# A change to a kernel

A Trainium2 kernel in Tile. Each change is traced through the code before it is run; then its result is given, and at the end why.

## The inputs

From the reference program:

~~~python
kernel_name = 'mk_seq_preln_d1_jaxref_r4_48d2ce'
~~~

The reference program's inputs, by name, type and shape:

~~~text
L0_attn_x: float32 [4, 2048, 256]
L0_attn_ln_w: float32 [256]
L0_attn_ln_b: float32 [256]
L0_attn_W_in: float32 [256, 1024]
L0_attn_conv_w: float32 [512, 1, 4]
L0_attn_conv_b: float32 [512]
L0_attn_W_xproj: float32 [512, 144]
L0_attn_W_dt: float32 [16, 512]
L0_attn_b_dt: float32 [512]
L0_attn_A_log: float32 [512, 64]
L0_attn_D: float32 [512]
L0_attn_W_out: float32 [512, 256]
L0_ffn_w_gate: int32 [768, 256]
L0_ffn_w_up: int32 [768, 256]
L0_ffn_w_down: int32 [256, 768]
~~~

## The kernel

This version passes the check below.

~~~python
import numpy as np
from contextlib import ExitStack
import concourse.bass as bass
import concourse.tile as tile
import concourse.bacc as _bacc
from concourse import mybir
from concourse.bass_utils import run_bass_kernel_spmd
from concourse.masks import make_identity
from concourse._compat import with_exitstack
F32 = mybir.dt.float32
BF16 = mybir.dt.bfloat16
I32 = mybir.dt.int32
AF = mybir.ActivationFunctionType
ALU = mybir.AluOpType
PSUM = bass.MemoryType.PSUM
DRAM = bass.MemoryType.DRAM
P = 128
T = 512
DM = 256
DI = 512
NS = 64
HID = 768
EPS = 1e-5
NSLOT = 6
EXP_LN = "natural_log_exp_and_others"
DVE_PAIRS = 3
LA = 2
C_AT = [0, 0] + [round(64 * k / 15) for k in range(1, 16)] + [64] * 16
EVAC_AT = [10, 18]
EXT_AT = 20
LOAD_AT = 15
RATE = 450
def layout_constants():
    sel = np.zeros((96, 16, 128), np.float32)
    for s in range(3):
        for d in range(2):
            for p in range(16):
                sel[s * 32 + d * 16 + p, p, d * 64 : (d + 1) * 64] = 1.0
    ext = np.zeros((128, 8, 32), np.float32)
    perm = np.zeros((128, 128), np.float32)
    for cg in range(4):
        for i in range(2):
            for t in range(8):
                for d in range(2):
                    c = (t % 2) * 16 + d * 8 + cg * 2 + i
                    ext[cg * 32 + i * 16 + 2 * t + d, t, c] = 1.0
                    perm[(t // 2) * 32 + c, d * 64 + (cg * 2 + i) * 8 + t] = 1.0
    return sel, ext, perm
@with_exitstack
def mamba_ffn_kernel(
    ctx: ExitStack,
    tc: tile.TileContext,
    x, ln_w, ln_b, W_in, conv_w, conv_b, W_xproj, W_dt, b_dt, A_log, Dp, W_out,
    w_gate, w_up, w_down, sel, ext, perm, out,
):
    nc = tc.nc
    B, L, _ = x.shape
    NQ = L // T
    ctx.enter_context(tc.manual_schedule())
    cp = ctx.enter_context(tc.tile_pool(name="cp", bufs=1))
    wk = ctx.enter_context(tc.tile_pool(name="wk", bufs=1))
    pd = ctx.enter_context(tc.tile_pool(name="pd", bufs=2, space=PSUM))
    pe = ctx.enter_context(tc.tile_pool(name="pe", bufs=3, space=PSUM))
    pc = ctx.enter_context(tc.tile_pool(name="pc", bufs=2, space=PSUM))
    px = ctx.enter_context(tc.tile_pool(name="px", bufs=1, space=PSUM))
    dr = ctx.enter_context(tc.tile_pool(name="dr", bufs=2, space=DRAM))
    held = [0]
    def done():
        held[0] -= 1
    def dense_ps(name):
        held[0] += 1
        return pd.tile([P, T], F32, tag="dense", name=name)
    def w8(name):
        return wk.tile([P, 4, T], F32, tag="w8", name=name, bufs=2)
    def w4(name):
        return wk.tile([P, 2, T], F32, tag="w4", name=name, bufs=3)
    def w2(name):
        return wk.tile([P, T], F32, tag="w2", name=name, bufs=4)
    def w1(name):
        return wk.tile([P, T], BF16, tag="w1", name=name, bufs=3)
    def small(name, n):
        return wk.tile([P, n], F32, tag="sm%d" % n, name=name, bufs=4)
    nc.scalar.preload_act_table_set(EXP_LN)
    ident = cp.tile([P, P], F32, tag="ident", name="ident")
    make_identity(nc, ident)
    eps = cp.tile([P, 1], F32, tag="eps", name="eps")
    nc.vector.memset(eps, EPS)
    ring = cp.tile([P, NSLOT, 8, T], F32, tag="ring", name="ring")
    win = cp.tile([P, 2, 2 * DI], F32, tag="win", name="win")
    nc.sync.dma_start(win, W_in.rearrange("(k p) n -> p k n", p=P))
    wx = cp.tile([P, 4, 16], F32, tag="wx", name="wx")
    wxp = cp.tile([P, 4, 32], F32, tag="wxp", name="wxp")
    wbc = cp.tile([P, 4, 128], F32, tag="wbc", name="wbc")
    wxv = W_xproj.rearrange("(k p) n -> p k n", p=P)
    nc.sync.dma_start(wx, wxv[:, :, 0:16])
    nc.sync.dma_start(wbc, wxv[:, :, 16:144])
    nc.vector.memset(wxp, 0.0)
    nc.vector.tensor_copy(wxp[:, :, 0:16], wx)
    wdt = cp.tile([P, DI], F32, tag="wdt", name="wdt")
    nc.vector.memset(wdt, 0.0)
    for k in range(4):
        nc.sync.dma_start(wdt[32 * k : 32 * k + 16, :], W_dt)
    wout = cp.tile([P, 4, DM], F32, tag="wout", name="wout")
    nc.sync.dma_start(wout, W_out.rearrange("(k p) n -> p k n", p=P))
    cw = cp.tile([P, 4, 4], F32, tag="cw", name="cw")
    nc.sync.dma_start(cw, conv_w.rearrange("(k p) o t -> p k (o t)", p=P))
    cb = cp.tile([P, 4], F32, tag="cb", name="cb")
    nc.sync.dma_start(cb, conv_b.rearrange("(k p) -> p k", p=P))
    bdt = cp.tile([P, 4], F32, tag="bdt", name="bdt")
    nc.sync.dma_start(bdt, b_dt.rearrange("(k p) -> p k", p=P))
    dd = cp.tile([P, 4], F32, tag="dd", name="dd")
    nc.sync.dma_start(dd, Dp.rearrange("(k p) -> p k", p=P))
    lnw = cp.tile([P, 2], F32, tag="lnw", name="lnw")
    nc.sync.dma_start(lnw, ln_w.rearrange("(k p) -> p k", p=P))
    lnb = cp.tile([P, 2], F32, tag="lnb", name="lnb")
    nc.sync.dma_start(lnb, ln_b.rearrange("(k p) -> p k", p=P))
    selb = cp.tile([96, 16, P], BF16, tag="selb", name="selb")
    sv = sel.rearrange("k p m -> k (p m)")
    for h in range(4):
        st = w2("selst%d" % h)
        nc.sync.dma_start(st[0:96, :], sv[:, h * T : (h + 1) * T])
        nc.vector.tensor_copy(
            selb.rearrange("k p m -> k (p m)")[:, h * T : (h + 1) * T], st[0:96, :]
        )
    exs = cp.tile([P, 8, 32], F32, tag="exs", name="exs")
    nc.sync.dma_start(exs, ext)
    prm = cp.tile([P, P], F32, tag="prm", name="prm")
    nc.sync.dma_start(prm, perm)
    a2 = cp.tile([P, 2, P], F32, tag="a2", name="a2")
    al = w2("al")[:, 0:256]
    alv = al.rearrange("p (d j n) -> p j d n", d=2, j=2)
    nc.sync.dma_start(
        al.rearrange("p (k n) -> p k n", k=4), A_log.rearrange("(k p) n -> p k n", p=P)
    )
    al2 = w2("al2")[:, 0:256]
    al2v = al2.rearrange("p (j d n) -> p j d n", d=2, j=2)
    nc.vector.tensor_copy(al2v, alv)
    pa = dense_ps("pa")
    for j in range(2):
        nc.tensor.transpose(pa[:, j * P : (j + 1) * P], al2[:, j * P : (j + 1) * P], ident)
    a2f = a2.rearrange("p j n -> p (j n)")
    nc.scalar.activation(a2f, pa[:, 0:256], AF.Exp)
    nc.vector.tensor_scalar(a2f, a2f, -1.0, None, ALU.mult)
    wgu = cp.tile([P, 2, 2 * HID], F32, tag="wgu", name="wgu")
    wd = cp.tile([P, 6, DM], F32, tag="wd", name="wd")
    for m, src in enumerate((w_gate, w_up)):
        for k in range(6):
            ti = wk.tile([P, DM], I32, tag="w2", name="wi%d_%d" % (m, k), bufs=4)
            nc.sync.dma_start(ti, src[k * P : (k + 1) * P, :])
            tf = w2("wf%d_%d" % (m, k))[:, 0:DM]
            nc.vector.tensor_scalar(tf, ti, 1.0 / 127.0, None, ALU.mult)
            pw = dense_ps("pw%d_%d" % (m, k))
            for c in range(2):
                nc.tensor.transpose(
                    pw[:, c * P : (c + 1) * P], tf[:, c * P : (c + 1) * P], ident
                )
            nc.scalar.copy(
                wgu[:, :, m * HID + k * P : m * HID + (k + 1) * P],
                pw[:, 0:256].rearrange("p (c m) -> p c m", c=2),
            )
    for c in range(2):
        for k3 in range(3):
            ti = wk.tile([P, DM], I32, tag="w2", name="wdi%d_%d" % (c, k3), bufs=4)
            nc.sync.dma_start(
                ti, w_down[c * P : (c + 1) * P, k3 * DM : (k3 + 1) * DM]
            )
            tf = w2("wdf%d_%d" % (c, k3))[:, 0:DM]
            nc.vector.tensor_scalar(tf, ti, 1.0 / 127.0, None, ALU.mult)
            pw = dense_ps("pwd%d_%d" % (c, k3))
            for j in range(2):
                nc.tensor.transpose(
                    pw[:, j * P : (j + 1) * P], tf[:, j * P : (j + 1) * P], ident
                )
            nc.scalar.copy(
                wd[:, k3 * 2 : k3 * 2 + 2, c * P : (c + 1) * P],
                pw[:, 0:256].rearrange("p (j m) -> p j m", j=2),
            )
    cz = cp.tile([P, 64, 32], F32, tag="cz", name="cz")
    nc.vector.memset(cz.rearrange("p a b -> p (a b)"), 0.0)
    carry = cp.tile([P, 256], F32, tag="carry", name="carry")
    ctail = cp.tile([P, 4, 3], F32, tag="ctail", name="ctail")
    def layer_stats(src, name):
        mv = wk.tile([P, 4, 2], F32, tag="mv", name="mv" + name, bufs=2)
        for s in range(4):
            st = wk.tile([P, 6], F32, tag="bst", name="st%s%d" % (name, s), bufs=4)
            nc.vector.bn_stats(st, src[:, s, :])
            nc.vector.bn_aggr(mv[:, s, :], st)
            if s == 1:
                yield
        return mv
    def layer_scale(mv, name):
        ve = small("ve" + name, 4)
        nc.vector.tensor_scalar(ve, mv[:, :, 1], EPS, None, ALU.add)
        rs = small("rs" + name, 4)
        nc.scalar.activation(rs, ve, AF.Ln)
        nc.scalar.activation(rs, rs, AF.Exp, scale=-0.5)
        yield
        t = small("nt" + name, 4)
        nc.vector.tensor_tensor(t, rs, rs, ALU.mult)
        nc.vector.scalar_tensor_tensor(t, t, -0.5, ve, ALU.mult, ALU.mult)
        nc.vector.scalar_tensor_tensor(rs, t, 1.5, rs, ALU.add, ALU.mult)
        nm = small("nm" + name, 4)
        nc.vector.scalar_tensor_tensor(nm, mv[:, :, 0], -1.0, rs, ALU.mult, ALU.mult)
        return rs, nm
    def as_tok(t):
        return t.rearrange("p a t -> p (a t)").rearrange("p (s c) -> p s c", s=4)
    def normalise(dst, src, sc):
        rs, nm = sc
        for s in range(4):
            nc.scalar.activation(
                dst[:, s, :], src[:, s, :], AF.Identity, bias=nm[:, s : s + 1], scale=rs[:, s : s + 1]
            )
            if s == 1:
                yield
        yield
    def stream(jobs):
        pend = None
        for mms, ev in jobs:
            ps = None
            for f, cost in mms:
                ps = f(ps)
                if pend:
                    pend[0](pend[1])
                    done()
                    pend = None
                yield cost
            pend = (ev, ps)
        pend[0](pend[1])
        done()
        yield
    def transposes(src, c, name):
        def f(ps):
            ps = dense_ps("pt%s_%d" % (name, c))
            for s in range(4):
                nc.tensor.transpose(ps[:, s * P : (s + 1) * P], src[:, s, c * P : (c + 1) * P], ident)
            return ps
        return [(f, 440)]
    def project(w, o, xT, name):
        def piece(c):
            def f(ps):
                if c == 0:
                    ps = dense_ps(name)
                nc.tensor.matmul(ps, w[:, c, o : o + P], xT[:, c, :], start=(c == 0), stop=(c == 1))
                return ps
            return f
        return [(piece(0), 860), (piece(1), 860)]
    def front(F):
        nm_, b, q = F["nm"], F["b"], F["q"]
        xt = as_tok(w4("x" + nm_))
        tok = x[b, q * T : (q + 1) * T, :].rearrange("(s p) c -> p s c", p=P)
        nc.sync.dma_start(xt, tok)
        for _ in range(3):
            yield
        mv = yield from layer_stats(xt, "a" + nm_)
        sc = yield from layer_scale(mv, "a" + nm_)
        xn = as_tok(w4("xn" + nm_))
        yield from normalise(xn, xt, sc)
        mv = yield from layer_stats(xn, "b" + nm_)
        sc = yield from layer_scale(mv, "b" + nm_)
        nc.vector.tensor_tensor(xt, xt, xn, ALU.add)
        rsum = dr.tile([P, 4, DM], F32, tag="rsum", name="rsum" + nm_)
        nc.sync.dma_start(rsum, xt)
        yield
        yield from normalise(xn, xn, sc)
        xnT = w4("xnT" + nm_)
        def ev_t(c):
            def ev(ps):
                nc.scalar.activation(
                    xnT[:, c, :], ps, AF.Identity, bias=lnb[:, c : c + 1], scale=lnw[:, c : c + 1]
                )
            return ev
        yield from stream([(transposes(xn, c, "f" + nm_), ev_t(c)) for c in range(2)])
        u = w8("u" + nm_)
        xis = {}
        def conv(k):
            xi = xis.pop(k)
            for j in range(3):
                nc.vector.scalar_tensor_tensor(
                    u[:, k, :], xi[:, j : j + T], cw[:, k, j : j + 1], u[:, k, :], ALU.mult, ALU.add
                )
            nc.vector.tensor_copy(ctail[:, k, :], xi[:, T : T + 3])
        def ev_x(k):
            def ev(ps):
                if k:
                    conv(k - 1)
                xi = wk.tile([P, T + 3], F32, tag="xi", name="xi%s_%d" % (nm_, k), bufs=1)
                xis[k] = xi
                if q == 0:
                    nc.vector.memset(xi[:, 0:3], 0.0)
                else:
                    nc.vector.tensor_copy(xi[:, 0:3], ctail[:, k, :])
                nc.scalar.copy(xi[:, 3 : T + 3], ps)
                nc.scalar.activation(
                    u[:, k, :], ps, AF.Identity, bias=cb[:, k : k + 1], scale=cw[:, k, 3:4]
                )
            return ev
        szs = []
        def ev_z(k):
            def ev(ps):
                if k == 0:
                    conv(3)
                if k % 2 == 0:
                    szs.append(w4("sz%s_%d" % (nm_, k)))
                nc.scalar.copy(szs[k // 2][:, k % 2, :], ps)
            return ev
        jobs = [(project(win, k * P, xnT, "pi%s_%d" % (nm_, k)), ev_x(k)) for k in range(4)]
        jobs += [(project(win, DI + k * P, xnT, "pz%s_%d" % (nm_, k)), ev_z(k)) for k in range(4)]
        yield from stream(jobs)
        nc.scalar.activation(u, u, AF.Silu)
        for h in range(2):
            nc.scalar.activation(szs[h], szs[h], AF.Silu)
        nc.scalar.preload_act_table_set(EXP_LN)
        yield
        szd = dr.tile([P, 4, T], F32, tag="szd", name="szd" + nm_)
        qd = dr.tile([P, 4, T], F32, tag="qd", name="qd" + nm_)
        b2 = wk.tile([P, T], F32, tag="b2", name="b2" + nm_, bufs=2)
        c2 = wk.tile([P, T], F32, tag="c2", name="c2" + nm_, bufs=1)
        dtr = w2("dtr" + nm_)
        def mm_bc(k):
            def f(ps):
                if k == 0:
                    ps = dense_ps("pb" + nm_)
                nc.tensor.matmul(ps, wbc[:, k, :], u[:, k, :], start=(k == 0), stop=(k == 3))
                return ps
            return f
        def ev_bc(ps):
            nc.scalar.copy(b2[0:64, :], ps[0:64, :])
            nc.scalar.copy(c2[64:128, :], ps[64:128, :])
            nc.sync.dma_start(b2[64:128, :], b2[0:64, :])
            nc.sync.dma_start(c2[0:64, :], c2[64:128, :])
        def mm_dt(ps):
            ps = dense_ps("pdt" + nm_)
            for k in range(4):
                nc.tensor.matmul(
                    ps[32 * k : 32 * k + 32, :], wxp[:, k, :], u[:, k, :], start=True, stop=True
                )
            return ps
        def ev_dt(ps):
            nc.scalar.copy(dtr, ps)
        yield from stream(
            [([(mm_dt, 940)], ev_dt), ([(mm_bc(k), 860) for k in range(4)], ev_bc)]
        )
        dusc = dr.tile([DI, T], F32, tag="dusc", name="dusc" + nm_)
        dsc = dr.tile([3, DI, T], BF16, tag="dsc", name="dsc" + nm_)
        for k in range(4):
            pv = dense_ps("pv%s_%d" % (nm_, k))
            nc.tensor.matmul(pv, wdt[:, k * P : (k + 1) * P], dtr, start=True, stop=True)
            yield 860
            e = w2("e%s_%d" % (nm_, k))
            nc.scalar.activation(e, pv, AF.Abs, bias=bdt[:, k : k + 1])
            r = w2("r%s_%d" % (nm_, k))
            nc.scalar.activation(r, pv, AF.Relu, bias=bdt[:, k : k + 1])
            done()
            nc.scalar.activation(e, e, AF.Exp, scale=-1.0)
            w = w2("w%s_%d" % (nm_, k))
            nc.vector.tensor_scalar(w, e, 1.0, None, ALU.add)
            nc.vector.scalar_tensor_tensor(e, w, -1.0, e, ALU.add, ALU.subtract)
            yield
            yield
            nc.scalar.activation(w, w, AF.Ln)
            nc.vector.tensor_tensor(w, w, e, ALU.subtract)
            nc.vector.tensor_tensor(r, r, w, ALU.add)
            nc.vector.tensor_tensor(w, r, u[:, k, :], ALU.mult)
            nc.sync.dma_start(dusc[k * P : (k + 1) * P, :], w)
            yield
            yield
            hi = w1("hi%s_%d" % (nm_, k))
            nc.scalar.copy(hi, r)
            nc.vector.tensor_tensor(e, r, hi, ALU.subtract)
            yield
            yield
            mid = w1("mid%s_%d" % (nm_, k))
            nc.scalar.copy(mid, e)
            lo = w1("lo%s_%d" % (nm_, k))
            nc.vector.tensor_tensor(lo, e, mid, ALU.subtract)
            for i, part in enumerate((hi, mid, lo)):
                nc.sync.dma_start(dsc[i, k * P : (k + 1) * P, :], part)
        F.update(b2=b2, c2=c2, dusc=dusc, dsc=dsc)
        for k in range(4):
            qq = w2("qq%s_%d" % (nm_, k))
            nc.vector.scalar_tensor_tensor(
                qq, u[:, k, :], dd[:, k : k + 1], szs[k // 2][:, k % 2, :], ALU.mult, ALU.mult
            )
            nc.sync.dma_start(qd[:, k, :], qq)
            if k % 2 == 1:
                nc.sync.dma_start(szd[:, k - 1 : k + 1, :], szs[k // 2])
            yield
        F.update(rsum=rsum, szd=szd, qd=qd)
    def y_half(F, hf):
        nm_ = F["nm"]
        if hf == 0:
            F["y2"] = w8("y2" + nm_)
        y2 = F["y2"]
        for rh in range(2):
            py = dense_ps("py%s_%d_%d" % (nm_, hf, rh))
            for r in range(4):
                nc.tensor.matmul(
                    py[:, r * P : (r + 1) * P], F["yt"][:, rh * 4 + r, :], prm, start=True, stop=True
                )
            yv = y2.rearrange("p (d h) t -> p d h t", d=2)[:, :, hf, rh * 256 : (rh + 1) * 256]
            yv4 = yv.rearrange("p d (r t) -> p d r t", r=4)
            for w, d_ in enumerate((F["szd"], F["qd"])):
                t_ = wk.tile([P, T], F32, tag="yl", name="yl%s_%d_%d_%d" % (nm_, hf, rh, w), bufs=1)
                nc.sync.dma_start(
                    t_.rearrange("p (d t) -> p d t", d=2),
                    d_.rearrange("p (d h) t -> p d h t", d=2)[:, :, hf, rh * 256 : (rh + 1) * 256],
                )
                for n in range(4):
                    yield 220 if w == 0 else 0
                if w == 0:
                    nc.vector.tensor_tensor(
                        yv4,
                        py.rearrange("p (r d t) -> p d r t", r=4, d=2),
                        t_.rearrange("p (d r t) -> p d r t", d=2, r=4),
                        ALU.mult,
                    )
                    done()
                else:
                    nc.vector.tensor_tensor(yv, yv, t_.rearrange("p (d t) -> p d t", d=2), ALU.add)
    def back(F):
        nm_ = F["nm"]
        y2 = F["y2"]
        x1 = as_tok(w4("x1" + nm_))
        nc.sync.dma_start(x1, F["rsum"])
        def mm_tok(w, src, h, s2, k0, k1, kn, name):
            def f(ps):
                if s2 == 0 and k0 == 0:
                    ps = dense_ps(name)
                s = h * 2 + s2
                for k in range(k0, k1):
                    nc.tensor.matmul(
                        ps[:, s2 * DM : (s2 + 1) * DM],
                        src(k)[:, s * P : (s + 1) * P],
                        w[:, k, :],
                        start=(k == 0),
                        stop=(k == kn - 1),
                    )
                return ps
            return (f, 430 * (k1 - k0))
        def ev_add(h):
            def ev(ps):
                xv = x1[:, h * 2 : h * 2 + 2, :]
                nc.vector.tensor_tensor(xv, xv, ps.rearrange("p (s c) -> p s c", s=2), ALU.add)
            return ev
        yield from stream(
            [
                (
                    [
                        mm_tok(wout, lambda k: y2[:, k, :], h, s2, k0, k0 + 2, 4, "po%s_%d" % (nm_, h))
                        for s2 in range(2)
                        for k0 in (0, 2)
                    ],
                    ev_add(h),
                )
                for h in range(2)
            ]
        )
        mv = yield from layer_stats(x1, "c" + nm_)
        sc = yield from layer_scale(mv, "c" + nm_)
        xn = as_tok(w4("x1n" + nm_))
        yield from normalise(xn, x1, sc)
        xT = w4("x1T" + nm_)
        def ev_t(c):
            def ev(ps):
                nc.scalar.copy(xT[:, c, :], ps)
            return ev
        yield from stream([(transposes(xn, c, "b" + nm_), ev_t(c)) for c in range(2)])
        hma = w8("hma" + nm_)
        hmb = w4("hmb" + nm_)
        hms = [hma[:, k, :] for k in range(4)] + [hmb[:, k, :] for k in range(2)]
        def ev_g(k):
            def ev(ps):
                nc.scalar.copy(hms[k], ps)
            return ev
        def ev_u(k):
            def ev(ps):
                nc.vector.tensor_tensor(hms[k], hms[k], ps, ALU.mult)
            return ev
        yield from stream(
            [(project(wgu, k * P, xT, "pg%s_%d" % (nm_, k)), ev_g(k)) for k in range(6)]
        )
        nc.scalar.activation(hma, hma, AF.Silu)
        nc.scalar.activation(hmb, hmb, AF.Silu)
        nc.scalar.preload_act_table_set(EXP_LN)
        yield from stream(
            [(project(wgu, HID + k * P, xT, "pu%s_%d" % (nm_, k)), ev_u(k)) for k in range(6)]
        )
        yield from stream(
            [
                (
                    [
                        mm_tok(wd, lambda k: hms[k], h, s2, k0, k0 + 2, 6, "pf%s_%d" % (nm_, h))
                        for s2 in range(2)
                        for k0 in (0, 2, 4)
                    ],
                    ev_add(h),
                )
                for h in range(2)
            ]
        )
        tok = out[F["b"], F["q"] * T : (F["q"] + 1) * T, :].rearrange("(s p) c -> p s c", p=P)
        nc.sync.dma_start(tok, x1)
        yield
    def fill_cz(F):
        c2v = F["c2"].rearrange("p (k i t) -> p k i t", i=2, t=8)
        czv = cz.rearrange("p (k i) (j t d) -> p k i j t d", i=2, j=2, d=2)
        for d in range(2):
            for i in range(2):
                nc.vector.tensor_copy(
                    czv[d * 64 : (d + 1) * 64, :, i, i, :, d],
                    c2v[d * 64 : (d + 1) * 64, :, i, :],
                )
    seq = []
    for b in range(B):
        for q in range(NQ):
            seq.append({"nm": "%d_%d" % (b, q), "b": b, "q": q})
    NG = len(seq) * 16
    groups = {}
    def place(G):
        F, g = seq[G // 16], G % 16
        s0 = (2 * G) % NSLOT
        return F, g, s0
    def load_group(G):
        F, g, s0 = place(G)
        stk = wk.tile([96, T], BF16, tag="stk", name="stk%d" % G, bufs=3)
        dv = F["dsc"].rearrange("s (d p) t -> s d p t", d=2)
        nc.sync.dma_start(stk, dv[:, :, g * 16 : (g + 1) * 16, :])
        duv = F["dusc"].rearrange("(d p) t -> d p t", d=2)
        for a in range(0, 16, 4):
            src = duv[:, g * 16 + a : g * 16 + a + 4, :].rearrange("d p t -> d (p t)")
            nc.sync.dma_start(
                ring[:, s0 + a // 8, a % 8 : a % 8 + 4, :].rearrange("p a t -> p (a t)"),
                src[:, None, :].to_broadcast([2, 64, 4 * T]),
            )
        groups[G] = stk
    def mult(G, eng, a0, a1):
        F, g, s0 = place(G)
        a = a0
        while a < a1:
            m = min(4 - a % 4, a1 - a)
            v = ring[:, s0 + a // 8, a % 8 : a % 8 + m, :]
            eng.tensor_tensor(v, v, F["b2"][:, None, :].to_broadcast([P, m, T]), ALU.mult)
            a += m
    aps = {}
    def delta_mm(i):
        G, p = i // 16, i % 16
        if G >= NG:
            return
        pp = pe.tile([P, T], F32, tag="exp", name="pp%d" % i)
        nc.tensor.matmul(pp, selb[:, p, :], groups[G], start=True, stop=True)
        aps[i] = pp
    def exp_step(i):
        G, p = i // 16, i % 16
        if G >= NG:
            return
        idx = (G % 16) * 16 + p
        nc.scalar.activation(aps[i], aps[i], AF.Exp, scale=a2f[:, idx : idx + 1])
    def scan_step(i):
        G, p = i // 16, i % 16
        F, g, s0 = place(G)
        idx = g * 16 + p
        v = ring[:, s0 + p // 8, p % 8, :]
        init = 0.0 if F["q"] == 0 else carry[:, idx : idx + 1]
        nc.vector.tensor_tensor_scan(v, aps.pop(i), v, init, ALU.mult, ALU.add)
    def carry_out(G):
        F, g, s0 = place(G)
        nc.vector.tensor_copy(
            carry[:, g * 16 : (g + 1) * 16].rearrange("p (s a) -> p s a", s=2),
            ring[:, s0 : s0 + 2, :, T - 1],
        )
    con = {}
    def contract(G, step):
        F, g, s0 = place(G)
        hv = ring[:, s0 : s0 + 2].rearrange("p s a t -> p (s a) t")
        if step == 0 and g == 0:
            fill_cz(F)
        for n in range(C_AT[step], C_AT[step + 1]):
            r8, k = n // 8, n % 8
            hb, r = r8 // 4, r8 % 4
            if n % 32 == 0:
                con["pm%d" % hb] = pc.tile([P, 4, P], F32, tag="pm", name="pm%d_%d" % (G, hb))
            cg, i = k % 4, k // 4
            blk = r8 * 8 + cg * 2 + i
            nc.tensor.matmul(
                con["pm%d" % hb][cg * 32 : cg * 32 + 32, r, :],
                cz[:, blk, :],
                hv[:, :, blk * 8 : blk * 8 + 8],
                start=(i == 0),
                stop=(i == 1),
            )
        if step in EVAC_AT:
            hb = EVAC_AT.index(step)
            if hb == 0:
                con["mm"] = wk.tile([P, 8, 16, 8], F32, tag="mm", name="mm%d" % G, bufs=1)
            nc.scalar.copy(
                con["mm"][:, hb * 4 : hb * 4 + 4].rearrange("p r a t -> p (r a t)"),
                con["pm%d" % hb].rearrange("p r m -> p (r m)"),
            )
        if step == EXT_AT:
            if g % 4 == 0:
                con["ex"] = px.tile([P, 4, 8, 16], F32, tag="ex", name="ex%d" % G)
            for jl in range(2):
                for jh in range(4):
                    nc.tensor.matmul(
                        con["ex"][jh * 32 : jh * 32 + 32, g % 4, :, :],
                        exs[:, jh * 2 + jl, :],
                        con["mm"][:, :, :, jh * 2 + jl],
                        start=(jl == 0),
                        stop=(jl == 1),
                    )
        if step == EXT_AT + 2 and g % 4 == 3:
            if g % 8 == 3:
                F["yt"] = wk.tile([P, 8, P], F32, tag="yt", name="yt%d" % G, bufs=1)
            h4 = (g % 8) // 4
            nc.scalar.copy(
                F["yt"][:, :, h4 * 64 : (h4 + 1) * 64].rearrange("p r (g a) -> p g r a", g=4),
                con["ex"],
            )
        if step == EXT_AT + 3 and g % 8 == 7:
            urgent.append(y_half(F, g // 8))
            if g == 15:
                work.append(back(F))
                n = G // 16 + 2
                if n < len(seq):
                    work.append(front(seq[n]))
    work = []
    held[0] = 0
    late = [0]
    urgent = []
    stat = [[0, 0], [0, 0]]
    on_urgent = [False]
    credit = [0]
    def dense_step(force=False):
        if not force:
            credit[0] = min(credit[0] + RATE, 3 * RATE)
            if credit[0] < 0:
                return
        while urgent or work:
            if not urgent:
                on_urgent[0] = False
            if urgent and (on_urgent[0] or held[0] <= 1):
                on_urgent[0] = True
                src = urgent
            else:
                src = work
            try:
                cst = next(src[0]) or 0
                credit[0] -= cst
                stat[src is urgent][0] += 1
                stat[src is urgent][1] += cst
                return
            except StopIteration:
                src.pop(0)
                on_urgent[0] = False
    for _ in front(seq[0]):
        pass
    load_group(0)
    load_group(1)
    mult(0, nc.gpsimd, 0, 16 - DVE_PAIRS)
    for i in range(LA):
        delta_mm(i)
    exp_step(0)
    if len(seq) > 1:
        work.append(front(seq[1]))
    for G in range(NG + 2):
        for p in range(16):
            i = G * 16 + p
            if G < NG:
                delta_mm(i + LA)
                exp_step(i + 1)
                scan_step(i)
                if p == 15:
                    carry_out(G)
            if 0 < G <= NG:
                contract(G - 1, p)
            if 1 < G:
                contract(G - 2, p + 16)
            if p == 0 and G + 1 < NG:
                mult(G + 1, nc.gpsimd, 0, 16 - DVE_PAIRS)
            if p == 8 and G < NG:
                mult(G, nc.vector, 16 - DVE_PAIRS, 16)
            if p == LOAD_AT and G + 2 < NG:
                if (G + 2) % 16 == 0:
                    while "dsc" not in seq[(G + 2) // 16]:
                        late[0] += 1
                        dense_step(True)
                load_group(G + 2)
            dense_step()
    while urgent or work:
        dense_step(True)
    print("late", late, stat)
def kernel(
    L0_attn_x, L0_attn_ln_w, L0_attn_ln_b, L0_attn_W_in, L0_attn_conv_w, L0_attn_conv_b,
    L0_attn_W_xproj, L0_attn_W_dt, L0_attn_b_dt, L0_attn_A_log, L0_attn_D, L0_attn_W_out,
    L0_ffn_w_gate, L0_ffn_w_up, L0_ffn_w_down,
):
    arrays = [
        L0_attn_x, L0_attn_ln_w, L0_attn_ln_b, L0_attn_W_in, L0_attn_conv_w, L0_attn_conv_b,
        L0_attn_W_xproj, L0_attn_W_dt, L0_attn_b_dt, L0_attn_A_log, L0_attn_D, L0_attn_W_out,
        L0_ffn_w_gate, L0_ffn_w_up, L0_ffn_w_down,
    ]
    arrays = [np.ascontiguousarray(a) for a in arrays] + list(layout_constants())
    nc = _bacc.Bacc("TRN2", target_bir_lowering=False, num_devices=1)
    aps = []
    ins = {}
    for i, a in enumerate(arrays):
        name = "in%d" % i
        aps.append(
            nc.dram_tensor(name, a.shape, mybir.dt.from_np(a.dtype), kind="ExternalInput").ap()
        )
        ins[name] = a
    o = nc.dram_tensor("out", L0_attn_x.shape, F32, kind="ExternalOutput").ap()
    with tile.TileContext(nc) as tc:
        mamba_ffn_kernel(tc, *aps, o)
    r = run_bass_kernel_spmd(nc, [ins], core_ids=[0])
    return r.results[0]["out"]
~~~

## The check

Each version is built for the chip and then run in the instruction-level simulator with its race detector on. The run must end, and the outputs must be finite and agree with the reference within bounds. A version can fail by a data race, a semaphore race, a deadlock, NaN or inf, wrong values, a read of memory that it has not written, or a refusal by the build. The simulator fills memory that was never written with NaN and refuses most reads of bytes that still belong to an earlier tile. Tile gives a tile its slot at its first write; tiles of one tag take their slots in the order in which the code first writes them, while other ready work may be reordered; a deadlock over slots is found when the kernel is built.

## Change 1, to the kernel above

~~~diff
--- before.py
+++ after.py
@@ -30,6 +30,7 @@
 EXT_AT = 20
 LOAD_AT = 15
 RATE = 450
+CLUSTER_AT = (3, 7)
 def layout_constants():
     sel = np.zeros((96, 16, 128), np.float32)
     for s in range(3):
@@ -306,6 +307,7 @@
         jobs = [(project(win, k * P, xnT, "pi%s_%d" % (nm_, k)), ev_x(k)) for k in range(4)]
         jobs += [(project(win, DI + k * P, xnT, "pz%s_%d" % (nm_, k)), ev_z(k)) for k in range(4)]
         yield from stream(jobs)
+        yield -1
         nc.scalar.activation(u, u, AF.Silu)
         for h in range(2):
             nc.scalar.activation(szs[h], szs[h], AF.Silu)
@@ -479,6 +481,7 @@
         yield from stream(
             [(project(wgu, k * P, xT, "pg%s_%d" % (nm_, k)), ev_g(k)) for k in range(6)]
         )
+        yield -1
         nc.scalar.activation(hma, hma, AF.Silu)
         nc.scalar.activation(hmb, hmb, AF.Silu)
         nc.scalar.preload_act_table_set(EXP_LN)
@@ -516,23 +519,33 @@
             seq.append({"nm": "%d_%d" % (b, q), "b": b, "q": q})
     NG = len(seq) * 16
     groups = {}
+    dve_done = set()
     def place(G):
         F, g = seq[G // 16], G % 16
         s0 = (2 * G) % NSLOT
         return F, g, s0
-    def load_group(G):
+    def load_delta(G):
         F, g, s0 = place(G)
         stk = wk.tile([96, T], BF16, tag="stk", name="stk%d" % G, bufs=3)
         dv = F["dsc"].rearrange("s (d p) t -> s d p t", d=2)
         nc.sync.dma_start(stk, dv[:, :, g * 16 : (g + 1) * 16, :])
+        groups[G] = stk
+    def load_du(G, a):
+        F, g, s0 = place(G)
         duv = F["dusc"].rearrange("(d p) t -> d p t", d=2)
+        src = duv[:, g * 16 + a : g * 16 + a + 4, :].rearrange("d p t -> d (p t)")
+        nc.sync.dma_start(
+            ring[:, s0 + a // 8, a % 8 : a % 8 + 4, :].rearrange("p a t -> p (a t)"),
+            src[:, None, :].to_broadcast([2, 64, 4 * T]),
+        )
+    def load_group(G):
+        load_delta(G)
         for a in range(0, 16, 4):
-            src = duv[:, g * 16 + a : g * 16 + a + 4, :].rearrange("d p t -> d (p t)")
-            nc.sync.dma_start(
-                ring[:, s0 + a // 8, a % 8 : a % 8 + 4, :].rearrange("p a t -> p (a t)"),
-                src[:, None, :].to_broadcast([2, 64, 4 * T]),
-            )
-        groups[G] = stk
+            load_du(G, a)
+    def dve_mult(G):
+        if G < NG and G not in dve_done:
+            dve_done.add(G)
+            mult(G, nc.vector, 16 - DVE_PAIRS, 16)
     def mult(G, eng, a0, a1):
         F, g, s0 = place(G)
         a = a0
@@ -629,6 +642,8 @@
     urgent = []
     stat = [[0, 0], [0, 0]]
     on_urgent = [False]
+    wait = [False]
+    now = [0, 0]
     credit = [0]
     def dense_step(force=False):
         if not force:
@@ -644,7 +659,15 @@
             else:
                 src = work
             try:
+                if src is work and wait[0]:
+                    if not force and now[1] not in CLUSTER_AT:
+                        return
+                    wait[0] = False
+                    dve_mult(now[0])
+                    dve_mult(now[0] + 1)
                 cst = next(src[0]) or 0
+                if cst < 0:
+                    wait[0], cst = True, 0
                 credit[0] -= cst
                 stat[src is urgent][0] += 1
                 stat[src is urgent][1] += cst
@@ -677,14 +700,18 @@
                 contract(G - 2, p + 16)
             if p == 0 and G + 1 < NG:
                 mult(G + 1, nc.gpsimd, 0, 16 - DVE_PAIRS)
-            if p == 8 and G < NG:
-                mult(G, nc.vector, 16 - DVE_PAIRS, 16)
-            if p == LOAD_AT and G + 2 < NG:
+            if p == 8:
+                dve_mult(G)
+            if p == LOAD_AT and 1 < G + 2 < NG:
                 if (G + 2) % 16 == 0:
                     while "dsc" not in seq[(G + 2) // 16]:
                         late[0] += 1
                         dense_step(True)
-                load_group(G + 2)
+                load_delta(G + 2)
+                load_du(G + 2, 0)
+            if p % 4 == LOAD_AT % 4 and p < 12 and 1 < G + 1 < NG:
+                load_du(G + 1, 4 * (p // 4) + 4)
+            now[0], now[1] = G, p
             dense_step()
     while urgent or work:
         dense_step(True)
~~~

### Trace

1. The diff, hunk by hunk.
 - `CLUSTER_AT = (3, 7)` is a new constant.
 - `front` and `back` each gain a `yield -1` before their Silu activations. No buffer is touched.
 - `load_group` is split into `load_delta` (tag `stk`, `groups[G]`) and `load_du(G, a)`, which fills four rows of `ring`. `dve_mult` with the set `dve_done` guards the vector multiply of rows 13 to 15.
 - `wait` and `now` are new Python state.
 - `dense_step` holds ordinary work at a -1 until p is 3 or 7, then calls `dve_mult` for the current and next group.
 - The main loop now calls `dve_mult(G)` at p = 8. At p = 15 it loads `stk` and rows 0 to 3 of group G+2. At p = 3, 7 and 11 it loads the later rows of group G+1.
 - There are no new tags, PSUM banks or explicit semaphores.

2. `yield -1`: can the sentinel upset a consumer? `for _ in front(seq[0]): pass` drops the value. In `dense_step`, `cst = next(src[0]) or 0` gives -1, then `wait[0], cst = True, 0`, so credit is unaffected. Other yields are 0, None or positive, so none is mistaken for the sentinel.

3. Can the hold spin or stall the trace? With `wait[0]` set and no force, `dense_step` returns, and the next p of 3 or 7 clears the flag if credit allows and no urgent work is chosen. The forced loops (`while "dsc" not in ...` and the final drain) pass `not force`, so they proceed. In the drain, `now[0]` is NG+1, and `G < NG` in `dve_mult` stops both calls. No endless Python loop results.

4. `load_delta`: does the `stk` rotation change? Group G+2 still gets its tile at p = 15 of G, one per group, with three slots. The last `delta_mm` on group G is issued at p = 13 of G through `LA = 2`, as before. `1 < G + 2` is true for every G ≥ 0, so it excludes nothing. This part closes on the unchanged placement of `stk`.

5. The `ring` loads, run by hand. `s0 = (2 * G) % 6`.
 - Group 0 uses slots 0 and 1, group 1 uses 2 and 3, group 2 uses 4 and 5, and group 3 returns to 0 and 1.
 - Before the loop, `load_group(0)` and `load_group(1)` load all 16 rows each, so slots 0 to 3 are full.
 - G = 0, p = 3, 7, 11: the condition `1 < G + 1` is 1 < 1, false. Nothing is loaded, which is right because group 1 is already in place.
 - G = 0, p = 15: `load_delta(2)` and `load_du(2, 0)`. This writes `ring[:, 4, 0:4, :]`, that is rows 0 to 3 of group 2.
 - G = 1, p = 3: `load_du(2, 4)` writes `ring[:, 4, 4:8]`. At p = 7, `load_du(2, 8)` writes `ring[:, 5, 0:4]`. At p = 11, `load_du(2, 12)` writes `ring[:, 5, 4:8]`.

6. Who reads those rows, and when? The line `if p == 0 and G + 1 < NG: mult(G + 1, nc.gpsimd, 0, 16 - DVE_PAIRS)` was not moved. At G = 1, p = 0 it is `mult(2, nc.gpsimd, 0, 13)`.
 - Pieces: a = 0 with m = 4 reads `ring[:, 4, 0:4]`, loaded at G = 0, p = 15.
 - a = 4 with m = 4 reads `ring[:, 4, 4:8]`, loaded only at G = 1, p = 3, later in program order.
 - a = 8 reads `ring[:, 5, 0:4]`, loaded at p = 7.
 - a = 12 with m = 1 reads `ring[:, 5, 4:5]`, loaded at p = 11.
 Each piece is `eng.tensor_tensor(v, v, ...)`, a read and a write in place.

7. Has anything written those bytes earlier? `ring` comes from `cp` with `bufs=1` and is never memset. Its writers are `load_du`, `mult` and `scan_step`. Before G = 1, p = 0, only groups 0 and 1 went through these, in slots 0 to 3, plus rows 0 to 3 of group 2. So `ring[:, 4, 4:8]` has had no writer, and the gpsimd multiply at a = 4 takes unwritten SBUF (NaN fill) as input.

8. Could Tile place the load first? Dependencies are recorded in code order. The later `load_du(2, 4)` overwrites bytes that the multiply reads and writes, so it must wait for the multiply. The order is therefore forced the wrong way: multiply, then load. This holds on every schedule.

9. What follows if the read were let through? The loads at p = 3, 7 and 11 replace the product with plain `dusc` rows, so rows 4 to 12 of group 2 never get the factor `b2`, and the scan uses wrong inputs. For group 3 at G = 2, p = 0 the slots hold group 0's scanned states, and again the load later discards the product. Every group from 2 onward has wrong rows 4 to 12. That would be a wrong-value failure, behind the unwritten read.

10. The vector multiply: `dve_mult(now[0] + 1)` runs at p = 3 or 7, while rows 12 to 15 of that next group arrive at p = 11. From G = 1 on it is also too early, and `dve_done` blocks the later correct call at p = 8. When it happens depends on when `front` or `back` reaches its -1. `dve_mult(now[0])` is sound: its rows were loaded by p = 11 of the previous group, and its scans start at p = 13.

11. Slot reuse under the later loads: G = 2, p = 3 loads group 3 into slot 0, which group 0's contraction reads. `C_AT` reaches 64 at step 16, so those reads are traced within G = 1. The load comes after and waits on them through Tile's tracking. No unordered access appears here. `F["b2"]` for group 16 exists, because the `"dsc"` loop at p = 15 of G = 14 runs the front past `F.update(b2=b2, ...)` in most trips, since `dsc` is set in that same update.

12. Correction to step 11: it is every trip, not most, as `b2` and `dsc` enter `F` in one call.

13. Weighing. The certain fault met first is at G = 1, p = 0: the gpsimd multiply of group 2 reads `ring[:, 4, 4:8]`, which nothing has written until p = 3. NaN as an intermediate is the symptom of that same read. Wrong values from step 9 and the early vector multiply of step 10 come later. The forecast is a read of never-written memory.

Verdict before the run: it reads memory that it has not written, or goes out of bounds (chance of passing: 2 in 100).

### Result

The version read memory that it had not written, or went out of bounds.

~~~text
RuntimeError: Attempt to read data for sbuf tensor ring_85 (id: 8) accessed memory that's uninitialized
~~~

## Trying a fix

Steps 6 and 7 found it: `ring_85`, with id 8, is the `ring` tile, read uninitialized by `mult(2, nc.gpsimd, 0, 13)`. Step 10 names the same slip in `dve_mult(now[0] + 1)`. Each multiply must follow its load, and rows 12 to 15 must arrive by p = 3.

~~~diff
--- before.py
+++ after.py
@@ -699,6 +699,7 @@
             if 1 < G:
                 contract(G - 2, p + 16)
-            if p == 0 and G + 1 < NG:
-                mult(G + 1, nc.gpsimd, 0, 16 - DVE_PAIRS)
+            if p % 4 == 0 and G + 1 < NG:
+                a = (0, 12, 4, 8)[p // 4]
+                mult(G + 1, nc.gpsimd, a, min(a + 4, 16 - DVE_PAIRS))
             if p == 8:
                 dve_mult(G)
@@ -711,5 +712,5 @@
                 load_du(G + 2, 0)
             if p % 4 == LOAD_AT % 4 and p < 12 and 1 < G + 1 < NG:
-                load_du(G + 1, 4 * (p // 4) + 4)
+                load_du(G + 1, (12, 4, 8)[p // 4])
             now[0], now[1] = G, p
             dense_step()
~~~

The next group's rows load as 0, 12, 4, 8 at p = 15, 3, 7, 11, and each gpsimd piece follows one step later. `dense_step` follows the p = 3 load, so both cluster points find rows 13 to 15 written. Every row is multiplied once before its scan, and no space is added. The remaining risk is a second fault from the shifted interleaving of held dense work, urgent work and rotating tiles; code order appears to keep those uses separate. Chance of passing: 88 in 100.

The patched version passed the check.

The run confirms that the read of unwritten `ring` bytes is gone; the patched version was not run on a chip. The patch cures the fault and keeps the spread loads, giving up only the single early gpsimd multiply. Rows 12 to 15 "must arrive by p = 3" only while `CLUSTER_AT` stays `(3, 7)`; moving those points to p = 11 or later would also do. The load-order hunk was not tested alone.

## Why change 1 failed

The code decides it: a read of `ring` needs an earlier write of those bytes, and `ring` is never memset. Before the change, `load_group(G + 2)` loaded all 16 rows ahead of every multiply of that group. A chip would be harmed too, though this is not run: the later loads replace the products, so from group 2 on rows 4 to 12 lack the factor `b2`.

The trace in hindsight. Steps 5 to 8 decided it and hold. The words "in most trips" in step 11 are false, and step 12 rightly corrects them. The result settles that such a read occurs in `ring`. Step 10's early vector multiply cannot be that read: before its -1 `front` yields costs of 2 × 440 and 16 × 860, 14640 in all, which at `RATE = 450` takes at least 33 calls of `dense_step`, so the -1 comes no earlier than G = 2, when all six slots have been written; `back` is queued only after group 15. That multiply was still too early, and the patched version mends it through the load order. Step 9's wrong values stay not run.

To carry over. When a bulk load is split into pieces issued at later loop steps, list every consumer of the buffer with its step and rows, and check that each comes after the piece that fills those rows, including consumers the change leaves in place.
